# A change to a kernel

A Trainium2 kernel in raw Bass. Each change is traced through the code before it is run; then its result is given, and at the end why.

## The inputs

From the reference program:

~~~python
kernel_name = 'mk_recurrent_d1_jaxref_r4_a3bbb2'
~~~

The reference program's inputs, by name, type and shape:

~~~text
L0_attn_hidden_states: float32 [4, 1024, 512]
L0_attn_Wq: float32 [512, 2048]
L0_attn_Wk: float32 [512, 2048]
L0_attn_Wv: float32 [512, 2048]
L0_attn_Wb: float32 [512, 16]
L0_attn_bb: float32 [16]
L0_attn_Wg: float32 [512, 2048]
L0_attn_Wo: float32 [2048, 512]
L0_attn_qconv_w: float32 [2048, 4]
L0_attn_qconv_b: float32 [2048]
L0_attn_kconv_w: float32 [2048, 4]
L0_attn_kconv_b: float32 [2048]
L0_attn_qn_w: float32 [128]
L0_attn_qn_b: float32 [128]
L0_attn_kn_w: float32 [128]
L0_attn_kn_b: float32 [128]
L0_ffn_w_r: float32 [512]
L0_ffn_b_r: float32 []
L0_ffn_w1: float32 [512, 2048]
L0_ffn_b1: float32 [2048]
L0_ffn_w2: float32 [2048, 512]
L0_ffn_b2: float32 [512]
~~~

## The kernel

This version passes the check below. Parts that the changes do not touch are left out, as marked.

~~~python
from contextlib import ExitStack
import numpy as np
import concourse.bass as bass
from concourse import mybir
ALU = mybir.AluOpType
ACT = mybir.ActivationFunctionType
F32 = mybir.dt.float32
F32R = mybir.dt.float32r
I32 = mybir.dt.int32
P = 128
EPS = 1e-5
BANK = 512
class Shapes:
    def __init__(self, x, wq, wb, qn_w, w1):
        self.B, self.L, self.D = x.shape
# ... lines 16 to 19 left out
        self.KC = self.D // P
        self.NC = self.L // P
        self.HALVES = self.L // BANK
        self.SEL = self.L // 2
        self.ST = self.SEL // P
        self.N = self.B * self.H
        self.BLK = self.F // P
# ... lines 27 to 29 left out
def after(eng, sem, n):
    if isinstance(n, int) and n <= 0:
        return
    eng.wait_ge(sem, n)
# ... lines 34 to 40 left out
def row(ap, n):
    return ap[n] if isinstance(n, int) else ap[bass.ds(n, 1)].squeeze(0)
def stage_tokens(nc, s, a, scratch, keep):
    B, L, D, H, KC, NC = s.B, s.L, s.D, s.H, s.KC, s.NC
    ROUTER = 32
    with ExitStack() as ctx:
        def sb(name, shape, dt=F32):
            return ctx.enter_context(nc.sbuf_tensor("tk_" + name, shape, dt))
        def two(name, shape, dt=F32):
            return [sb(f"{name}{i}", shape, dt) for i in range(2)]
        def sem(name):
            return ctx.enter_context(nc.semaphore("tk_" + name))
# ... lines 53 to 78 left out
        S = {n: sem(n) for n in names.split()}
        x_loaded = [[sem(f"x_loaded{i}_{half}") for half in range(2)] for i in range(2)]
        w_recurrence, w_loaded = keep["w_raw"], keep["w_loaded"]
        x_rows = a["x"].rearrange("b (c p) d -> b p c d", p=P)
# ... lines 83 to 87 left out
        def _(sp):
            def load_x(par, b):
                for half in range(2):
                    chunks = slice(half * NC // 2, (half + 1) * NC // 2)
                    sp.dma_start(x_in[par][:, chunks], x_rows[b][:, chunks]).then_inc(x_loaded[par][half], 16)
            with nc.allow_non_contiguous_dma("small constants"):
                load_x(0, B - 1)
                sp.dma_start(w_raw[:, :, 0:H], a["wb"].rearrange("(k p) h -> p k h", p=P)).then_inc(S["consts_loaded"], 16)
                sp.dma_start(w_raw[:, :, ROUTER:ROUTER + 1], a["w_r"].rearrange("(k p o) -> p k o", p=P, o=1)
                             ).then_inc(S["consts_loaded"], 16)
                sp.dma_start(bias[0:H], a["bb"].rearrange("(h o) -> h o", o=1)).then_inc(S["consts_loaded"], 16)
                sp.dma_start(bias[ROUTER:ROUTER + 1], a["b_r"].rearrange("(h o) -> h o", o=1)
                             ).then_inc(S["consts_loaded"], 16)
                load_x(1, B - 2)
            for n, b, par in sequences:
# ... lines 103 to 105 left out
                elif b == 1:
                    for i in range(2):
                        for j, name in enumerate(("wq", "wk", "wv")):
                            sp.dma_start(w_recurrence[i][:, j], a[name].rearrange("(k p) n -> p k n", p=P)[:, :, i * P:(i + 1) * P]
                                         ).then_inc(w_loaded[i], 16)
# ... lines 111 to 121 left out
            for stored in ("score_stored", "decay_stored", "cum_stored"):
                sp.wait_ge(S[stored], 16 * B)
            for stored in ("hi_stored", "lo_stored"):
                sp.wait_ge(S[stored], 16 * (B - 1))
        @block.gpsimd
        def _(pool):
            nc.gpsimd.memset(minus_half[:], -0.5).then_inc(S["consts_set"], 1)
            nc.gpsimd.memset(w_hi[:].bitcast(F32), 0.0).then_inc(S["consts_set"], 1)
            nc.gpsimd.memset(w_lo[:].bitcast(F32), 0.0).then_inc(S["consts_set"], 1)
            nc.gpsimd.memset(keep["ident"][:], 0.0).then_inc(S["consts_set"], 1)
            nc.gpsimd.memset(inside[:], 1.0).then_inc(S["consts_set"], 1)
            pool.wait_ge(S["consts_set"], 5)
            nc.gpsimd.affine_select(out=keep["ident"][:], in_=keep["ident"][:], compare_op=ALU.not_equal,
                                    fill=1.0, base=0, pattern=[[-1, P]], channel_multiplier=1
                                    ).then_inc(S["consts_set"], 1)
            nc.gpsimd.memset(inside[:].rearrange("h (c t) -> h c t", t=P)[:, :, 0:1], 0.0).then_inc(S["consts_set"], 1)
# ... lines 138 to 140 left out
            pool.wait_ge(w_loaded[0], 16 * 3)
# ... lines 142 to 146 left out
        def _(act):
            act.wait_ge(S["consts_loaded"], 64)
            act.wait_ge(S["consts_set"], 3)
# ... lines 150 to 152 left out
            def normalise(n, par):
                act.wait_ge(S["shift_done"], n + 1)
                act.wait_ge(S["rstd_done"], n + 1)
                after(act, S["t_done"], KC * n)
                for c in range(NC):
                    last = nc.scalar.activation(xn[:, c], x_in[par][:, c], ACT.Identity,
                                                bias=shift[par][:, c:c + 1], scale=rstd[par][:, c:c + 1])
                last.then_inc(S["xn_done"], 1)
# ... lines 161 to 176 left out
        def _(dve):
# ... lines 178 to 207 left out
            dve.wait_ge(S["consts_set"], 7)
            for n, b, par in sequences:
# ... lines 210 to 222 left out
                nc.vector.tensor_tensor(decay[:], one_minus[:], inside[:], ALU.mult).then_inc(S["decay_done"], 1)
# ... lines 224 to 230 left out
                nc.vector.tensor_copy(keep["beta_steps"][:, :, b * H:(b + 1) * H], ps_tok[:]).then_inc(S["tok_done"], 1)
        @block.tensor
        def _(pe):
            pe.wait_ge(S["consts_set"], 6)
            for n, b, par in sequences:
# ... lines 236 to 247 left out
                for half in range(s.HALVES):
                    cols = slice(half * BANK, (half + 1) * BANK)
                    for k in range(KC):
                        nc.tensor.matmul(ps_gate[:, cols], w_hi[:, k], xt_hi[:, k, cols], start=k == 0, stop=False)
                        nc.tensor.matmul(ps_gate[:, cols], w_hi[:, k], xt_lo[:, k, cols], start=False, stop=False)
                        last = nc.tensor.matmul(ps_gate[:, cols], w_lo[:, k], xt_hi[:, k, cols],
                                                start=False, stop=k == KC - 1)
                last.then_inc(S["gate_mm"], 1)
                pe.wait_ge(S["beta_done"], n + 1)
                after(pe, S["tok_done"], n)
# ... lines 258 to 263 stand in the diff
        self.nc, self.s, self.keep = nc, s, keep
        self.x = a["x"].rearrange("b l d -> (b l) d")
        self.ids = sb("ids", [P, s.B, s.ST], I32)
        self.x_rows = sb("x_rows", [P, s.ST, s.D])
# ... lines 268 to 273 left out
        names = "ids_loaded minus_half_set x_loaded x_kept stats_done mean_done var_done rstd_done shift_done xn_done"
        self.S = {n: ctx.enter_context(nc.semaphore("kept_" + n)) for n in names.split()}
    def load_ids(self, sp, scratch):
        s = self.s
        rows = scratch["ids"].rearrange("(b h p t) o -> h p b (t o)", p=P, t=s.ST, h=s.L // s.SEL)[0]
        sp.dma_start(self.ids[:], rows).then_inc(self.S["ids_loaded"], 16)
# ... lines 280 to 291 left out
        nc, s, S = self.nc, self.s, self.S
# ... lines 293 to 312 left out
                                     ).then_inc(self.S["rstd_done"], 1)
    def shifts(self, dve, b):
        dve.wait_ge(self.S["rstd_done"], b + 1)
# ... lines 316 to 326 stand in the diff
    B, L, H, KC, NC, N = s.B, s.L, s.H, s.KC, s.NC, s.N
    TAPS = a["qconv_w"].shape[1]
    PAD = TAPS - 1
    LAG_B, LAG_C, LAG_D = 1, 2, 3
    PEELED_PAIRS = 2
    PAIRS = N // 2
    PPS = s.PAIRS_PER_SEQ
    with ExitStack() as ctx:
        def sb(name, shape, dt=F32):
            return ctx.enter_context(nc.sbuf_tensor("rc_" + name, shape, dt))
        def two(name, shape, dt=F32):
            return [sb(f"{name}{i}", shape, dt) for i in range(2)]
        def sem(name):
            return ctx.enter_context(nc.semaphore("rc_" + name))
        ident = keep["ident"]
        xt_hi, xt_lo = keep["xt_hi"], keep["xt_lo"]
# ... lines 343 to 350 stand in the diff
        k_cm = two("k_cm", [P, L])
        k_state = two("k_state", [P, NC, P])
        v_beta = two("v_beta", [P, NC, P])
        decay_all = two("decay_all", [P, L])
        cum_all = two("cum_all", [P, L])
        dmat = two("dmat", [P, NC, P])
# ... lines 357 to 359 left out
        o_sb = two("o_sb", [P, NC, P])
# ... lines 361 to 374 left out
        ps_proj = ctx.enter_context(nc.psum_tensor("rc_ps_proj", [P, 2, L], F32))
        ps_work = ctx.enter_context(nc.psum_tensor("rc_ps_work", [P, 2, L], F32))
        names = """consts_loaded consts_set v_half
            q_projected k_projected v_projected q_raw k_raw q_tap k_tap q_conv k_conv q_silu k_silu v_copied
            q_turned k_turned q_tok k_tok stats_q stats_k small_done rstd_done shift_done q_normed k_normed
# ... lines 380 to 382 left out
        S = {n: sem(n) for n in names.split()}
        S["w_split"], w_loaded = keep["w_split"], keep["w_loaded"]
        xt_loaded = [sem(f"xt_loaded{i}") for i in range(2)]
# ... lines 386 to 392 stand in the diff
        o_rows = scratch["o"].rearrange("(c p) n -> p c n", p=P)
        W_PARTS, CONV_PARTS = 3, 4
        class At:
            def __init__(self, u, par, lag=0):
# ... lines 397 to 399 left out
                self.live = not isinstance(self.i, int) or 0 <= self.i < N
        def after_step(eng, name, i, per=1, part=None):
            if isinstance(i, int):
# ... lines 403 to 405 left out
            eng.wait_ge(S[name], per * i + (per if part is None else part))
        def after_pair(eng, semaphore, pair, per=16):
            if isinstance(pair, int) and pair < 0:
                return
            eng.wait_ge(semaphore, per * pair + per)
# ... lines 411 to 423 left out
        def _(sp):
            def load_weights(pair, head):
                for par in range(2):
                    after(sp, S["w_split"], 2 * (2 * pair + par - 1))
                    for j in range(W_PARTS):
                        sp.dma_start(w_raw[par][:, j], w_views[j][:, :, bass.ds((head + par) * P, P)]
                                     ).then_inc(w_loaded[par], 16)
# ... lines 431 to 443 left out
            with nc.allow_non_contiguous_dma("per-channel constants"):
                for half in range(s.HALVES):
                    sp.sem_inc(xt_loaded[half], 32)
                for j in range(2):
                    for n, name in enumerate((("qn_w", "qn_b"), ("kn_w", "kn_b"))[j]):
                        sp.dma_start(norm[:, j, n:n + 1], a[name].rearrange("(n o) -> n o", o=1)
                                     ).then_inc(S["consts_loaded"], 16)
                sp.dma_start(score_tok[:], scratch["score"].rearrange("b (c p) -> p (b c)", p=P)
                             ).then_inc(S["consts_loaded"], 16)
                load_constants(0, 0, 0)
                with sp.Fori(0, B - 1) as b:
# ... lines 455 to 458 left out
                    for half in range(s.HALVES):
                        cols = slice(half * BANK, (half + 1) * BANK)
                        sp.wait_ge(S[("v_half", "v_projected")[half]], b * H + H)
                        for part, name in ((xt_hi, "xt_hi"), (xt_lo, "xt_lo")):
                            sp.dma_start(part[:, :, cols].bitcast(F32), row(scratch[name], b + 1)[:, :, cols]
                                         ).then_inc(xt_loaded[half], 16)
                    load_constants((b + 1) * PPS, 0, b + 1)
# ... lines 466 to 471 stand in the diff
        def _(pool):
            nc.gpsimd.memset(minus_half[:], -0.5).then_inc(S["consts_set"], 1)
            nc.gpsimd.memset(raw[0][:, 0:PAD], 0.0).then_inc(S["consts_set"], 1)
            nc.gpsimd.memset(raw[1][:, 0:PAD], 0.0).then_inc(S["consts_set"], 1)
            for c in range(NC):
                last = nc.gpsimd.tensor_copy(chunk_ident[:, c], ident[:])
            last.then_inc(S["consts_set"], 1)
            nc.gpsimd.iota(token_row[:], pattern=[[1, L]], base=0, channel_multiplier=0,
                           allow_small_or_imprecise_dtypes=True).then_inc(S["consts_set"], 1)
            nc.gpsimd.iota(token_col[:], pattern=[[0, B], [P, NC]], base=0, channel_multiplier=1,
                           allow_small_or_imprecise_dtypes=True).then_inc(S["consts_set"], 1)
            nc.gpsimd.iota(first_slot[:], pattern=[[L, B], [0, NC]], base=0, channel_multiplier=0,
                           allow_small_or_imprecise_dtypes=True).then_inc(S["consts_set"], 1)
# ... lines 485 to 492 left out
            def step(u, par):
                B_, D_, nxt = At(u, par, LAG_B), At(u, par, LAG_D), At(u, par, -1)
# ... lines 495 to 528 left out
            pool.wait_ge(S["scattered"], 16 * PAIRS)
        @block.scalar
        def _(act):
            act.wait_ge(S["consts_loaded"], 16 * 5)
            act.wait_ge(S["consts_set"], 7)
# ... lines 534 to 542 left out
            def step(u, par):
                A_, B_, C_, D_ = (At(u, par, lag) for lag in (0, LAG_B, LAG_C, LAG_D))
                proj_of = lambda pos: ps_proj[:, (par + pos) % 2]
                def ready(j, name_in, name_out, out):
# ... lines 547 to 552 left out
                    nc.scalar.activation(out[:], work(par, j), ACT.Identity,
                                         bias=norm[:, j, 1:2], scale=norm[:, j, 0:1]).then_inc(S[name_out], 1)
                def own_raw(j):
                    n = "qk"[j]
                    after_step(act, n + "_projected", A_.i)
                    after_step(act, n + "_conv", A_.i - 1, PAD)
                    nc.scalar.activation(raw[j][:, PAD:], proj_of(j), ACT.Copy).then_inc(S[n + "_raw"], 1)
                def tap(j):
                    n = "qk"[j]
# ... lines 562 to 568 stand in the diff
                    n = "qk"[j]
                    after_step(act, n + "_turned", B_.i)
                    after_step(act, n + "_back", B_.i - 1)
                    nc.scalar.activation(tok[j][:], work(par, 2 + j), ACT.Copy).then_inc(S[n + "_tok"], 1)
# ... lines 573 to 579 stand in the diff
                    silu(0)
                if A_.live:
                    own_raw(0)
                if C_.live:
                    ready(1, "k_back", "k_ready", k_cm[C_.par])
                if B_.live:
# ... lines 586 to 598 left out
                if A_.live:
                    after_step(act, "v_projected", A_.i)
                    after_step(act, "v_turned", A_.i - 2)
                    nc.scalar.activation(v_cm[par][:], proj_of(2), ACT.Copy).then_inc(S["v_copied"], 1)
                if D_.live:
# ... lines 604 to 607 left out
                    act.dma_start(o_rows[:, :, bass.ds(D_.i * P, P)], o_sb[D_.par][:]).then_inc(o_stored[D_.par], 16)
                if B_.live:
                    after_step(act, "rstd_done", B_.i)
                    after_step(act, "shift_done", B_.i)
                    for c in range(NC):
                        last = nc.scalar.activation(tok[1][:, c], tok[1][:, c], ACT.Identity,
                                                    bias=small[:, 7, 1, c:c + 1], scale=small[:, 6, 1, c:c + 1])
                    last.then_inc(S["k_normed"], 1)
# ... lines 616 to 623 stand in the diff
            dve.wait_ge(S["consts_set"], 7)
            def work(par, pos):
                return ps_work[:, (par + pos) % 2]
            def chunks(ap):
                return ap.rearrange("p (c t) -> p c t", t=P)
            def step(u, par):
                A_, B_, C_, D_ = (At(u, par, lag) for lag in (0, LAG_B, LAG_C, LAG_D))
                def convolve(j):
                    n = "qk"[j]
                    after_step(dve, n + "_raw", B_.i)
                    after_step(dve, n + "_tap", B_.i)
# ... lines 635 to 642 stand in the diff
                    after_step(dve, n + "_tok", B_.i)
                    for c in range(NC):
                        last = nc.vector.bn_stats(stats[:, j, c], tok[j][:, c])
                    last.then_inc(S["stats_" + n], 1)
                def variance():
                    m_even, q_even, m_odd, q_odd = (stats[:, :, :, n] for n in (1, 2, 4, 5))
                    after_step(dve, "stats_q", B_.i)
                    after_step(dve, "stats_k", B_.i)
                    after_step(dve, "q_normed", B_.i - 1)
                    after_step(dve, "k_normed", B_.i - 1)
# ... lines 653 to 664 left out
                def normalise():
                    after_step(dve, "rstd_done", B_.i)
                    nc.vector.scalar_tensor_tensor(out=small[:, 7], in0=small[:, 0], scalar=-0.5, in1=small[:, 6],
                                                   op0=ALU.mult, op1=ALU.mult).then_inc(S["shift_done"], 1)
                    after_step(dve, "shift_done", B_.i)
                    for c in range(NC):
                        last = nc.vector.tensor_scalar(tok[0][:, c], tok[0][:, c], small[:, 6, 0, c:c + 1],
                                                       small[:, 7, 0, c:c + 1], ALU.mult, ALU.add)
                    last.then_inc(S["q_normed"], 1)
# ... lines 674 to 676 left out
                if C_.live:
                    after_pair(dve, decay_loaded[C_.par], C_.pair)
                    after_step(dve, "scores_done", C_.i - 2)
                    nc.vector.tensor_tensor_scan(dmat[C_.par][:].rearrange("p c t -> p (c t)"), decay_all[C_.par][:],
                                                 chunk_ident[:].rearrange("p c t -> p (c t)"), 0.0,
                                                 ALU.mult, ALU.add).then_inc(S["dmat_done"], 1)
# ... lines 683 to 714 left out
                if C_.live:
# ... lines 716 to 718 left out
                    gate = keep["beta_steps"][:, :, bass.ds(C_.i, 1)].to_broadcast([P, NC, P])
# ... lines 720 to 723 left out
            def ranks(u):
# ... lines 725 to 740 left out
                nc.vector.tensor_scalar(token_id[:], token_col[:, bass.ds(u, 1)], 1.0, first_slot[:, bass.ds(u, 1)],
                                        ALU.mult, ALU.add).then_inc(S["id_done"], 1)
# ... lines 743 to 745 left out
        def _(pe):
# ... lines 747 to 752 left out
            def step(u, par):
                A_, B_, C_, D_ = (At(u, par, lag) for lag in (0, LAG_B, LAG_C, LAG_D))
                def project(pos, half):
# ... lines 756 to 763 left out
                    if pos == 0:
                        pe.wait_ge(xt_loaded[half], (A_.i // H) * 32 + 32)
                    out = ps_proj[:, (par + pos) % 2, half * BANK:(half + 1) * BANK]
                    cols = slice(half * BANK, (half + 1) * BANK)
                    for k in range(KC):
                        hi, lo = w_hi[par][:, pos, k], w_lo[par][:, pos, k]
# ... lines 770 to 788 left out
                if B_.live:
                    after_step(pe, "q_silu", B_.i)
                    after_step(pe, "q_ready", C_.i)
                    turn(work(par, 2), lambda c: act_cm[0][:, c * P:(c + 1) * P]).then_inc(S["q_turned"], 1)
                if A_.live:
                    project(1, 0)
                if B_.live:
                    after_step(pe, "k_silu", B_.i)
                    after_step(pe, "k_ready", C_.i)
                    turn(work(par, 3), lambda c: act_cm[1][:, c * P:(c + 1) * P]).then_inc(S["k_turned"], 1)
# ... lines 799 to 833 left out
                if D_.live:
# ... lines 835 to 837 left out
                    for c in range(NC):
                        out = work(par, 8)[:, c * P:(c + 1) * P]
                        last = nc.tensor.matmul(out, scores[:, c], v_beta[D_.par][:, c], start=True, stop=c == 0)
                        if c:
# ... lines 842 to 848 stand in the diff
    tag = "gt_" if gated else "ff_"
    GROUP = 4
    GROUPS = BLK // GROUP
    WIDE = GROUP * P
    with ExitStack() as ctx:
        def sb(name, shape, dt=F32):
            return ctx.enter_context(nc.sbuf_tensor(tag + name, shape, dt))
        def two(name, shape, dt=F32):
            return [sb(f"{name}{i}", shape, dt) for i in range(2)]
        def sem(name):
            return ctx.enter_context(nc.semaphore(tag + name))
        ident = keep["ident"]
        up_hi = sb("up_hi", [P, GROUPS, KC, WIDE], F32R)
# ... lines 862 to 869 stand in the diff
        wide_hi = two("wide_hi", [P, SEL], F32R)
        wide_lo = two("wide_lo", [P, SEL], F32R)
# ... lines 872 to 879 stand in the diff
            result = sb("result", [P, ST, D])
            ids_f = sb("ids_f", [P, B, ST])
            seq_shift = sb("seq_shift", [P, B, ST])
            o_ids_f = sb("o_ids_f", [P, B, ST])
        ps_up = ctx.enter_context(nc.psum_tensor(tag + "ps_up", [P, 2, SEL], F32))
        ps_turn = ctx.enter_context(nc.psum_tensor(tag + "ps_turn", [P, 2, SEL], F32))
        ps_out = ctx.enter_context(nc.psum_tensor(tag + "ps_out", [P, ST, D], F32))
        names = """consts_loaded w_hi_done w_lo_done x_turned x_hi_done x_lo_done
            up_mm wide_done wide_hi_done wide_lo_done down_mm stored"""
# ... lines 889 to 903 stand in the diff
            return isinstance(b, int) and b == B - 1
# ... lines 905 to 940 stand in the diff
                    sp.dma_start(x_rows[:], row(kept_x, b)).then_inc(S["x_loaded"], 16)
                peeled(sp, 1, B, sequence)
            if not gated:
# ... lines 944 to 950 stand in the diff
            def gather(out, source, index):
                return nc.gpsimd.indirect_dma_start(out=out, out_offset=None, in_=source,
                                                    in_offset=bass.IndirectOffsetOnAxis(ap=index, axis=0))
            def gather_o(b, g):
                if b or g > 1:
                    pool.wait_ge(S["o_turned"], BLK * b + GROUP * (g - 1))
                into = o_rows[g % 2] if gated else keep["o_rows"]
                for t in range(ST):
                    gather(into[:, t], scratch["o"].rearrange("l (g w) -> (l g) w", w=WIDE),
                           o_ids[:, g, b, t:t + 1]).then_inc(o_gathered[g % 2], 16)
            def scatter(b):
# ... lines 962 to 964 left out
                for t in range(ST):
                    nc.gpsimd.indirect_dma_start(
                        out=a["out"].rearrange("b l d -> (b l) d"),
                        out_offset=bass.IndirectOffsetOnAxis(ap=ids[:, b, t:t + 1], axis=0),
                        in_=x_rows[:, t], in_offset=None).then_inc(S["stored"], 16)
            if gated:
                for b in range(B):
                    if b:
                        gather_o(b, 0)
                    gather_o(b, 1)
                    if b:
                        scatter(b - 1)
# ... lines 977 to 979 left out
                pool.wait_ge(S["stored"], 16 * ST * B)
            else:
                nc.gpsimd.iota(seq_shift[:], pattern=[[-(L * B - 1) * GROUPS, B], [0, ST]], base=0,
                               channel_multiplier=0, allow_small_or_imprecise_dtypes=True
                               ).then_inc(S["seq_shift_set"], 1)
# ... lines 985 to 996 stand in the diff
                after(act, S["up_mm"], BLK * b)
                for k in range(KC):
                    act.wait_ge(S["x_turned"], KC * b + k + 1)
                    nc.scalar.activation(xt_hi[:, k], ps_turn[:, k % 2], ACT.Copy).then_inc(S["x_hi_done"], 1)
            def normalise(b):
                act.wait_ge(kept.S["x_loaded"], 16 * (ST * b + ST))
# ... lines 1003 to 1009 stand in the diff
                split_x(b)
                for m in range(BLK):
                    if pieces and m % GROUP == 0 and m // GROUP + 1 < GROUPS:
                        for n in range(4):
# ... lines 1014 to 1021 stand in the diff
                                             bias=b1[:, m:m + 1]).then_inc(S["wide_done"], 1)
                    act.wait_ge(S["wide_done"], BLK * b + m + 1)
                    after(act, S["down_mm"], BLK * b + m - 1)
                    nc.scalar.activation(wide_hi[m % 2][:], wide[m % 2][:], ACT.Copy).then_inc(S["wide_hi_done"], 1)
                    if not gated and m == NORM_M and not is_last(b):
                        normalise(b + 1)
                    if gated and m == SILU_M:
# ... lines 1029 to 1038 stand in the diff
            sequence(B - 1)
# ... lines 1040 to 1046 stand in the diff
                dve.wait_ge(kept.S["ids_loaded"], 16)
                nc.vector.tensor_copy(ids_f[:], ids[:]).then_inc(S["ids_f_done"], 1)
                dve.wait_ge(S["ids_f_done"], 1)
                dve.wait_ge(S["seq_shift_set"], 1)
                nc.vector.scalar_tensor_tensor(out=o_ids_f[:], in0=ids_f[:], scalar=float(B * GROUPS),
                                               in1=seq_shift[:], op0=ALU.mult, op1=ALU.add
                                               ).then_inc(S["o_ids_f_done"], 1)
                dve.wait_ge(S["o_ids_f_done"], 1)
                for g in range(GROUPS):
                    last = nc.vector.tensor_scalar(o_ids[:, g], o_ids_f[:], float(g), None, ALU.add)
                last.then_inc(S["o_ids_done"], 1)
            def finish(b):
                dve.wait_ge(S["down_mm"], BLK * b + BLK)
                if gated:
                    dve.wait_ge(S["silu_done"], b + 1)
                    for t in range(ST):
# ... lines 1063 to 1069 stand in the diff
            def plus(b):
                dve.wait_ge(S["times_done"], ST * b + ST)
                dve.wait_ge(S["x_loaded"], 16 * b + 16)
                nc.vector.tensor_tensor(x_rows[:], x_rows[:], ffn, ALU.add).then_inc(S["plus_done"], 1)
            def sequence(b, pieces=False):
                for k in range(KC):
                    dve.wait_ge(S["x_hi_done"], KC * b + k + 1)
                    nc.vector.tensor_tensor(xt_lo[:, k], ps_turn[:, k % 2], xt_hi[:, k].bitcast(F32), ALU.subtract
# ... lines 1078 to 1080 left out
                for m in range(BLK):
                    if pieces and m % GROUP == 0 and m // GROUP + 1 < GROUPS:
                        for n in range(4):
                            split_piece(4 * (m // GROUP + 1) + n)
                    if gated:
                        dve.wait_ge(S["gate_done"], BLK * b + m + 1)
# ... lines 1087 to 1093 stand in the diff
                    nc.vector.tensor_tensor(wide_lo[m % 2][:], wide[m % 2][:], wide_hi[m % 2][:].bitcast(F32),
                                            ALU.subtract).then_inc(S["wide_lo_done"], 1)
                    if gated and m == PLUS_M and not pieces:
                        plus(b - 1)
                    if not gated and not is_last(b):
                        if m == STAT_M:
# ... lines 1100 to 1115 stand in the diff
        @block.tensor
        def _(pe):
            def turn_x(b, k):
                if gated and k < 2:
                    after(pe, S["wide_done"], BLK * b + k - 1)
                else:
                    after(pe, S["x_lo_done"], KC * b + k - 1)
                for t in range(ST):
                    last = nc.tensor.transpose(ps_turn[:, k % 2, t * P:(t + 1) * P],
                                               xn_rows[:, t, k * P:(k + 1) * P], ident[:])
                last.then_inc(S["x_turned"], 1)
            def up(b, m):
                g, j = divmod(m, GROUP)
                if isinstance(b, int) and b == 0 and j % HALF_G == 0:
                    pe.wait_ge(S["w_lo_done"], 4 * g + j // HALF_G + 1)
                after(pe, S["gate_done" if gated else "wide_done"], BLK * b + m - 1)
                for k in range(KC):
# ... lines 1133 to 1135 left out
                    hi, lo = (w[:, g, k, j * P:(j + 1) * P] for w in (up_hi, up_lo))
# ... lines 1137 to 1141 left out
                if gated:
# ... lines 1143 to 1146 left out
                    else:
                        pe.wait_ge(S["wide_done"], BLK * b + m - 1)
# ... lines 1149 to 1152 left out
            def down(b, m):
                g, j = divmod(m, GROUP)
                if isinstance(b, int) and b == 0 and j % HALF_G == 0:
                    pe.wait_ge(S["w_lo_done"], 4 * g + 2 + j // HALF_G + 1)
                pe.wait_ge(S["wide_hi_done"], BLK * b + m + 1)
                pe.wait_ge(S["wide_lo_done"], BLK * b + m + 1)
                for t in range(ST):
                    if m == 0:
                        after(pe, S["times_done" if gated else "result_done"], ST * (b - 1) + t + 1)
                    cols = slice(t * P, (t + 1) * P)
                    hi, lo = wide_hi[m % 2][:, cols], wide_lo[m % 2][:, cols]
# ... lines 1164 to 1167 left out
            def sequence(b):
                if gated:
                    pe.wait_ge(keep["xn_loaded"], 16 * b + 16)
                else:
                    pe.wait_ge(kept.S["xn_done"], b + 1)
# ... lines 1173 to 1194 left out
def build(nc, a):
    s = Shapes(a["x"], a["wq"], a["wb"], a["qn_w"], a["w1"])
    def dram(name, shape, dt=F32):
        return nc.dram_tensor("scratch_" + name, shape, dt).ap()
    scratch = {
# ... lines 1200 to 1202 left out
        "decay": dram("decay", [s.N, s.L]),
        "cum": dram("cum", [s.N, s.L]),
        "o": dram("o", [s.L, s.B * s.HD]),
        "ids": dram("ids", [s.B * s.L, 1], I32),
        "kept_x": dram("kept_x", [s.B * s.SEL, s.D]),
        "kept_xn": dram("kept_xn", [s.B * s.SEL, s.D]),
        "ffn": dram("ffn", [s.B * s.SEL, s.D]),
    }
# ... lines 1211 to 1237 stand in the diff
        stage_kept_tokens(nc, s, a, scratch, keep, kept, gated=True)
def kernel(**inputs):
    import concourse.bacc as bacc
# ... lines 1241 to 1252 left out
    result = run_bass_kernel_spmd(nc, [arrays], core_ids=[0])
    return result.results[0]["out"]
~~~

## The check

Each version is built for the chip and then run in the instruction-level simulator with its race detector on. The run must end, and the outputs must be finite and agree with the reference within bounds. A version can fail by a data race, a semaphore race, a deadlock, NaN or inf, wrong values, a read of memory that it has not written, or a refusal by the build. The simulator fills memory that was never written with NaN and refuses most reads of bytes that still belong to an earlier tile.

## Change 1, to the kernel above

~~~diff
--- before.py
+++ after.py
@@ -258,6 +258,15 @@
                 for c in range(NC):
                     last = nc.tensor.transpose(ps_tok[:, c], beta[:, c * P:(c + 1) * P], keep["ident"][0:H, 0:H])
                 last.then_inc(S["tok_mm"], 1)
+def weight_piece(s, a, keep, gated, n):
+    up, down = (a["wg"], a["wo"]) if gated else (a["w1"], a["w2"])
+    g, part = divmod(n, 4)
+    first = (4 * g + 2 * (part % 2)) * P
+    place = keep["staging"][:, n % 2]
+    if part < 2:
+        return up.rearrange("(k p) n -> p k n", p=P)[:, :, first:first + 2 * P], place
+    return (down[first:first + 2 * P, :].rearrange("(m p) n -> p m n", p=P),
+            place.rearrange("p k w -> p (k w)").rearrange("p (m d) -> p m d", d=s.D))
 class KeptRows:
     def __init__(self, nc, s, a, ctx, keep):
         sb = lambda name, shape, dt=F32: ctx.enter_context(nc.sbuf_tensor("kept_" + name, shape, dt))
@@ -316,11 +325,11 @@
         self.nc.vector.scalar_tensor_tensor(out=self.shift[:], in0=self.mean_var[:, :, 0], scalar=-1.0,
                                             in1=self.rstd[:], op0=ALU.mult, op1=ALU.mult
                                             ).then_inc(self.S["shift_done"], 1)
-    def normalise(self, act, b, xn_rows):
+    def normalise(self, act, b):
         act.wait_ge(self.S["shift_done"], b + 1)
         act.wait_ge(self.S["rstd_done"], b + 1)
         for t in range(self.s.ST):
-            last = self.nc.scalar.activation(xn_rows[:, t], self.x_rows[:, t], ACT.Identity,
+            last = self.nc.scalar.activation(self.keep["xn_rows"][:, t], self.x_rows[:, t], ACT.Identity,
                                              bias=self.shift[:, t:t + 1], scale=self.rstd[:, t:t + 1])
         last.then_inc(self.S["xn_done"], 1)
 def stage_recurrence(nc, s, a, scratch, keep, kept):
@@ -343,8 +352,8 @@
         w_raw, w_hi, w_lo = keep["w_raw"], keep["w_hi"], keep["w_lo"]
         conv = two("conv", [P, 2, TAPS + 1])
         norm = sb("norm", [P, 2, 2])
-        raw = [sb("raw_q", [P, PAD + L]), sb("raw_k", [P, PAD + L])]
-        act_cm = [sb("act_q", [P, L]), sb("act_k", [P, L])]
+        raw = [keep["raw"][:, j * (PAD + L):(j + 1) * (PAD + L)] for j in range(2)]
+        act_cm = [keep["xn_rows"][:].rearrange("p t d -> p (t d)")[:, j * L:(j + 1) * L] for j in range(2)]
         tok = [sb("tok_q", [P, NC, P]), sb("tok_k", [P, NC, P])]
         v_cm = two("v_cm", [P, L])
         q_cm = two("q_cm", [P, L])
@@ -386,7 +395,7 @@
         conv_loaded = [sem(f"conv_loaded{i}") for i in range(2)]
         decay_loaded = [sem(f"decay_loaded{i}") for i in range(2)]
         cum_loaded = [sem(f"cum_loaded{i}") for i in range(2)]
-        o_stored = [sem(f"o_stored{i}") for i in range(2)]
+        o_stored = keep["o_stored"]
         w_views = [a[n].rearrange("(k p) n -> p k n", p=P) for n in ("wq", "wk", "wv")]
         conv_w = [a["qconv_w"], a["kconv_w"]]
         conv_b = [a["qconv_b"].rearrange("(n o) -> n o", o=1), a["kconv_b"].rearrange("(n o) -> n o", o=1)]
@@ -466,6 +475,11 @@
                 with sp.Fori(0, PPS - 1) as hp:
                     load_weights((B - 1) * PPS + hp + 1, hp * 2 + 2)
                     load_constants((B - 1) * PPS + hp + 1, hp * 2 + 2, B - 1)
+                sp.wait_ge(S["q_conv"], PAD * N)
+                sp.wait_ge(S["k_conv"], PAD * N)
+                for n in range(2):
+                    source, staged = weight_piece(s, a, keep, False, n)
+                    sp.dma_start(staged, source).then_inc(keep["piece_loaded"][False][n], 16)
                 sp.wait_ge(S["scattered"], 16 * PAIRS)
                 kept.load_ids(sp, scratch)
         @block.gpsimd
@@ -562,7 +576,7 @@
                     if j == 0:
                         after_pair(act, conv_loaded[par], A_.pair, 16 * CONV_PARTS)
                     after_step(act, n + "_turned", A_.i - 1)
-                    nc.scalar.activation(act_cm[j][:], proj_of(j), ACT.Identity,
+                    nc.scalar.activation(act_cm[j], proj_of(j), ACT.Identity,
                                          bias=conv[par][:, j, TAPS:TAPS + 1],
                                          scale=conv[par][:, j, PAD:TAPS]).then_inc(S[n + "_tap"], 1)
                 def tokens(j):
@@ -573,7 +587,7 @@
                 def silu(j):
                     n = "qk"[j]
                     after_step(act, n + "_conv", B_.i, PAD)
-                    nc.scalar.activation(act_cm[j][:], act_cm[j][:], ACT.Silu).then_inc(S[n + "_silu"], 1)
+                    nc.scalar.activation(act_cm[j], act_cm[j], ACT.Silu).then_inc(S[n + "_silu"], 1)
                 if C_.live:
                     ready(0, "q_back", "q_ready", q_cm[C_.par])
                 if B_.live:
@@ -616,8 +630,8 @@
             def work(par, pos):
                 return ps_work[:, (par + pos) % 2]
             steps(act, step)
-            for par in range(2):
-                act.wait_ge(o_stored[par], 16 * PAIRS)
+            act.wait_ge(S["k_turned"], N)
+            kept.normalise(act, 0)
         @block.vector
         def _(dve):
             dve.wait_ge(S["consts_loaded"], 16 * 5)
@@ -635,8 +649,8 @@
                     for t in range(PAD):
                         if t:
                             after_step(dve, n + "_conv", B_.i, PAD, t)
-                        nc.vector.scalar_tensor_tensor(out=act_cm[j][:], in0=raw[j][:, t:t + L],
-                                                       scalar=conv[B_.par][:, j, t:t + 1], in1=act_cm[j][:],
+                        nc.vector.scalar_tensor_tensor(out=act_cm[j], in0=raw[j][:, t:t + L],
+                                                       scalar=conv[B_.par][:, j, t:t + 1], in1=act_cm[j],
                                                        op0=ALU.mult, op1=ALU.add).then_inc(S[n + "_conv"], 1)
                 def statistics(j):
                     n = "qk"[j]
@@ -842,7 +856,6 @@
                             last = nc.tensor.matmul(out, q_cum[:, c * P:(c + 1) * P], states[:, c - 1],
                                                     start=False, stop=True)
                     last.then_inc(S["outputs_mm"], 1)
-            pe.wait_ge(S["consts_set"], 4)
             steps(pe, step)
 def stage_kept_tokens(nc, s, a, scratch, keep, kept, gated):
     B, L, H, KC, ST, SEL, BLK, D = s.B, s.L, s.H, s.KC, s.ST, s.SEL, s.BLK, s.D
@@ -862,8 +875,7 @@
         up_lo = sb("up_lo", [P, GROUPS, KC, WIDE], F32R)
         down_hi = sb("down_hi", [P, GROUPS, GROUP, D], F32R)
         down_lo = sb("down_lo", [P, GROUPS, GROUP, D], F32R)
-        staging = sb("staging", [P, 2, KC, WIDE // 2])
-        xn_rows, x_rows, ids = keep["xn_rows"], kept.x_rows, kept.ids
+        staging, xn_rows, x_rows, ids = keep["staging"], keep["xn_rows"], kept.x_rows, kept.ids
         xt_hi = sb("xt_hi", [P, KC, SEL], F32R)
         xt_lo = sb("xt_lo", [P, KC, SEL], F32R)
         wide = two("wide", [P, SEL])
@@ -872,8 +884,8 @@
         o_ids = keep["o_ids"]
         if gated:
             o_rows = [keep["o_rows"], sb("o_rows1", [P, ST, WIDE])]
-            gate = two("gate", [P, SEL])
-            ffn = staging[:].rearrange("p i k w -> p (i k w)").rearrange("p (t d) -> p t d", d=D)
+            gate = sb("gate", [P, SEL])
+            ffn = staging.rearrange("p i k w -> p (i k w)").rearrange("p (t d) -> p t d", d=D)
         else:
             b1 = sb("b1", [P, BLK])
             b2 = sb("b2", [P, D])
@@ -889,15 +901,13 @@
         names += """ x_loaded o_turned gate_done ffn_loaded silu_done times_done plus_done""" if gated else """
             xn_kept result_done seq_shift_set ids_f_done o_ids_f_done o_ids_done"""
         S = {n: sem(n) for n in names.split()}
-        w_loaded = [sem(f"w_loaded{i}") for i in range(2)]
+        w_loaded = keep["piece_loaded"][gated]
         o_gathered = keep["o_gathered"]
-        up_w, down_w = (a["wg"], a["wo"]) if gated else (a["w1"], a["w2"])
-        up_view = up_w.rearrange("(k p) n -> p k n", p=P)
-        down_view = down_w.rearrange("(m p) n -> p m n", p=P)
         PIECES = 4 * GROUPS
         HALF_W, HALF_G = WIDE // 2, GROUP // 2
         by_rank = lambda name: scratch[name].rearrange("(b p t) d -> b p t d", p=P, t=ST)
         ffn_rows, kept_x, kept_xn = by_rank("ffn"), by_rank("kept_x"), by_rank("kept_xn")
+        ffn_stored = keep["ffn_stored"]
         STAT_M, SHIFT_M, NORM_M = 4, 6, 9
         PLUS_M, SILU_M = 2, 13
         def is_last(b):
@@ -905,36 +915,41 @@
         def piece(n):
             g, part = divmod(n, 4)
             half = part % 2
+            staged = weight_piece(s, a, keep, gated, n)[1]
             if part < 2:
                 cols = slice(half * HALF_W, (half + 1) * HALF_W)
-                return (up_view[:, :, g * WIDE + half * HALF_W:g * WIDE + (half + 1) * HALF_W],
-                        staging[:, n % 2], up_hi[:, g, :, cols], up_lo[:, g, :, cols])
+                return staged, up_hi[:, g, :, cols], up_lo[:, g, :, cols]
             blocks = slice(half * HALF_G, (half + 1) * HALF_G)
-            staged = staging[:, n % 2].rearrange("p k w -> p (k w)").rearrange("p (m d) -> p m d", d=D)
-            return (down_view[:, g * GROUP + half * HALF_G:g * GROUP + (half + 1) * HALF_G, :],
-                    staged, down_hi[:, g, blocks], down_lo[:, g, blocks])
+            return staged, down_hi[:, g, blocks], down_lo[:, g, blocks]
         block = ctx.enter_context(nc.Block())
         @block.sync
         def _(sp):
             with nc.allow_non_contiguous_dma("per-channel constants"):
-                for n in range(PIECES):
-                    after(sp, S["w_lo_done"], n - 1)
-                    sp.dma_start(piece(n)[1], piece(n)[0]).then_inc(w_loaded[n % 2], 16)
-                    if n == 1 and not gated:
+                for n in range(2, PIECES):
+                    sp.wait_ge(S["w_lo_done"], n - 1)
+                    source, staged = weight_piece(s, a, keep, gated, n)
+                    sp.dma_start(staged, source).then_inc(w_loaded[n % 2], 16)
+                    if n == 3 and not gated:
                         sp.dma_start(b1[:], a["b1"].rearrange("(m p) -> p m", p=P)).then_inc(S["consts_loaded"], 16)
                         sp.dma_start(b2[:], a["b2"].partition_broadcast(P)).then_inc(S["consts_loaded"], 16)
                 if not gated:
+                    for n in range(2):
+                        sp.wait_ge(S["w_lo_done"], PIECES)
+                        source, staged = weight_piece(s, a, keep, True, n)
+                        sp.dma_start(staged, source).then_inc(keep["piece_loaded"][True][n], 16)
                     sp.dma_start(a["out"].rearrange("b l d -> (b l) d"),
                                  a["x"].rearrange("b l d -> (b l) d")).then_inc(keep["out_copied"], 16)
                 def sequence(b):
                     if not gated:
                         sp.wait_ge(S["result_done"], ST * b + ST)
-                        sp.dma_start(row(ffn_rows, b), result[:]).then_inc(S["stored"], 16)
+                        sp.dma_start(row(ffn_rows, b), result[:]).then_inc(ffn_stored, 16)
                         return
                     if not (isinstance(b, int) and b == 0):
                         sp.wait_ge(S["x_turned"], KC * b)
                         sp.dma_start(xn_rows[:], row(kept_xn, b)).then_inc(keep["xn_loaded"], 16)
                     sp.wait_ge(S["w_lo_done"], PIECES)
+                    if isinstance(b, int) and b == 0:
+                        sp.wait_ge(ffn_stored, 16 * B)
                     after(sp, S["plus_done"], b)
                     sp.dma_start(ffn, row(ffn_rows, b)).then_inc(S["ffn_loaded"], 16)
                     after(sp, S["stored"], 16 * ST * b)
@@ -944,7 +959,6 @@
                 sp.wait_ge(S["x_turned"], KC * B)
                 sp.wait_ge(S["xn_kept"], 16 * B)
                 sp.dma_start(xn_rows[:], kept_xn[0]).then_inc(keep["xn_loaded"], 16)
-                sp.wait_ge(S["stored"], 16 * B)
                 sp.wait_ge(kept.S["x_kept"], 16 * B)
         @block.gpsimd
         def _(pool):
@@ -985,12 +999,14 @@
                 for b in range(1, B):
                     kept.gather(pool, b)
                     kept.rstd_of(pool, b)
+                for stored in keep["o_stored"]:
+                    pool.wait_ge(stored, 16 * (s.N // 2))
                 pool.wait_ge(S["o_ids_done"], 1)
                 gather_o(0, 0)
         @block.scalar
         def _(act):
             def split_piece(n):
-                _, staged, hi, _ = piece(n)
+                staged, hi, _ = piece(n)
                 act.wait_ge(w_loaded[n % 2], 16 * (n // 2 + 1))
                 nc.scalar.activation(hi, staged, ACT.Copy).then_inc(S["w_hi_done"], 1)
             def split_x(b):
@@ -1003,7 +1019,9 @@
                 act.dma_start(row(kept_x, b), x_rows[:]).then_inc(kept.S["x_kept"], 16)
                 after(act, S["x_turned"], KC * b)
                 after(act, S["xn_kept"], 16 * b)
-                kept.normalise(act, b, xn_rows)
+                kept.normalise(act, b)
+                keep_normalised(b)
+            def keep_normalised(b):
                 act.wait_ge(kept.S["xn_done"], b + 1)
                 act.dma_start(row(kept_xn, b), xn_rows[:]).then_inc(S["xn_kept"], 16)
             def sequence(b, pieces=False):
@@ -1014,8 +1032,8 @@
                             split_piece(4 * (m // GROUP + 1) + n)
                     act.wait_ge(S["up_mm"], BLK * b + m + 1)
                     if gated:
-                        after(act, S["wide_done"], BLK * b + m - 1)
-                        nc.scalar.activation(gate[m % 2][:], ps_up[:, m % 2], ACT.Silu).then_inc(S["gate_done"], 1)
+                        after(act, S["wide_done"], BLK * b + m)
+                        nc.scalar.activation(gate[:], ps_up[:, m % 2], ACT.Silu).then_inc(S["gate_done"], 1)
                     else:
                         after(act, S["wide_lo_done"], BLK * b + m - 1)
                         nc.scalar.activation(wide[m % 2][:], ps_up[:, m % 2], ACT.Gelu_apprx_tanh,
@@ -1029,10 +1047,12 @@
                         act.wait_ge(S["ffn_loaded"], 16 * b + 16)
                         nc.scalar.activation(ffn, ffn, ACT.Silu).then_inc(S["silu_done"], 1)
             if not gated:
-                normalise(0)
-                act.wait_ge(S["consts_loaded"], 32)
+                act.dma_start(kept_x[0], x_rows[:]).then_inc(kept.S["x_kept"], 16)
+                keep_normalised(0)
             for n in range(4):
                 split_piece(n)
+            if not gated:
+                act.wait_ge(S["consts_loaded"], 32)
             sequence(0, True)
             with act.Fori(1, B - 1) as b:
                 sequence(b)
@@ -1040,7 +1060,7 @@
         @block.vector
         def _(dve):
             def split_piece(n):
-                _, staged, hi, lo = piece(n)
+                staged, hi, lo = piece(n)
                 dve.wait_ge(S["w_hi_done"], n + 1)
                 nc.vector.tensor_tensor(lo, staged, hi.bitcast(F32), ALU.subtract).then_inc(S["w_lo_done"], 1)
             def o_indices():
@@ -1063,7 +1083,7 @@
                         nc.vector.tensor_tensor(ffn[:, t], ps_out[:, t], ffn[:, t], ALU.mult
                                                 ).then_inc(S["times_done"], 1)
                 else:
-                    after(dve, S["stored"], 16 * b)
+                    after(dve, ffn_stored, 16 * b)
                     for t in range(ST):
                         nc.vector.tensor_tensor(result[:, t], ps_out[:, t], b2[:], ALU.add
                                                 ).then_inc(S["result_done"], 1)
@@ -1087,7 +1107,7 @@
                         dve.wait_ge(S["o_turned"], BLK * b + m + 1)
                         after(dve, S["wide_hi_done"], BLK * b + m - 1)
                         after(dve, S["wide_lo_done"], BLK * b + m - 1)
-                        nc.vector.tensor_tensor(wide[m % 2][:], ps_turn[:, m % 2], gate[m % 2][:], ALU.mult
+                        nc.vector.tensor_tensor(wide[m % 2][:], ps_turn[:, m % 2], gate[:], ALU.mult
                                                 ).then_inc(S["wide_done"], 1)
                     dve.wait_ge(S["wide_hi_done"], BLK * b + m + 1)
                     after(dve, S["down_mm"], BLK * b + m - 1)
@@ -1100,16 +1120,16 @@
                             kept.statistics(dve, b + 1)
                         if m == SHIFT_M:
                             kept.shifts(dve, b + 1)
+            for n in range(4):
+                split_piece(n)
             if not gated:
                 dve.wait_ge(S["consts_loaded"], 32)
-            for n in range(4):
-                split_piece(n)
             sequence(0, True)
+            if not gated:
+                o_indices()
             with dve.Fori(1, B - 1) as b:
                 sequence(b)
             sequence(B - 1)
-            if not gated:
-                o_indices()
             finish(B - 1)
             if gated:
                 plus(B - 1)
@@ -1211,27 +1231,34 @@
     with ExitStack() as ctx:
         keep = {
             "ident": ctx.enter_context(nc.sbuf_tensor("ident", [P, P], F32)),
-            "beta_steps": ctx.enter_context(nc.sbuf_tensor("beta_steps", [P, s.NC, s.N], F32)),
             "carrier_dve": ctx.enter_context(nc.semaphore("carrier_dve")),
             "carrier_pe": ctx.enter_context(nc.semaphore("carrier_pe")),
             "carrier_sp": ctx.enter_context(nc.semaphore("carrier_sp")),
             "carrier_pool": ctx.enter_context(nc.semaphore("carrier_pool")),
             "w_loaded": [ctx.enter_context(nc.semaphore(f"w_loaded{i}")) for i in range(2)],
             "w_split": ctx.enter_context(nc.semaphore("w_split")),
+            "piece_loaded": [[ctx.enter_context(nc.semaphore(f"piece_loaded{stage}_{i}")) for i in range(2)]
+                             for stage in (3, 4)],
+            "o_stored": [ctx.enter_context(nc.semaphore(f"o_stored{i}")) for i in range(2)],
+            "ffn_stored": ctx.enter_context(nc.semaphore("ffn_stored")),
             "xn_loaded": ctx.enter_context(nc.semaphore("xn_loaded")),
             "o_gathered": [ctx.enter_context(nc.semaphore(f"o_gathered{i}")) for i in range(2)],
             "out_copied": ctx.enter_context(nc.semaphore("out_copied")),
         }
         kept = KeptRows(nc, s, a, ctx, keep)
+        raw_width = s.L + a["qconv_w"].shape[1] - 1
+        keep["raw"] = ctx.enter_context(nc.sbuf_tensor("raw", [P, 2 * raw_width], F32))
+        keep["staging"] = keep["raw"][:, 0:2 * s.L].rearrange("p (i k w) -> p i k w", i=2, k=s.KC)
+        keep["xn_rows"] = ctx.enter_context(nc.sbuf_tensor("xn_rows", [P, s.ST, s.D], F32))
         with ExitStack() as first_stages:
             for part in ("xt_hi", "xt_lo"):
                 keep[part] = first_stages.enter_context(nc.sbuf_tensor(part, [P, s.KC, s.L], F32R))
+            keep["beta_steps"] = first_stages.enter_context(nc.sbuf_tensor("beta_steps", [P, s.NC, s.N], F32))
             for part, dt in (("w_raw", F32), ("w_hi", F32R), ("w_lo", F32R)):
                 keep[part] = [first_stages.enter_context(nc.sbuf_tensor(f"{part}{i}", [P, 3, s.KC, P], dt))
                               for i in range(2)]
             stage_tokens(nc, s, a, scratch, keep)
             stage_recurrence(nc, s, a, scratch, keep, kept)
-        keep["xn_rows"] = ctx.enter_context(nc.sbuf_tensor("xn_rows", [P, s.ST, s.D], F32))
         keep["o_rows"] = ctx.enter_context(nc.sbuf_tensor("o_rows", [P, s.ST, s.D], F32))
         keep["o_ids"] = ctx.enter_context(nc.sbuf_tensor("o_ids", [P, s.HD // s.D, s.B, s.ST], I32))
         stage_kept_tokens(nc, s, a, scratch, keep, kept, gated=False)
~~~

### Trace

1. Hunks in order.
 - `weight_piece`: returns a DRAM view and half of `keep["staging"]`.
 - `KeptRows.normalise`: now writes `self.keep["xn_rows"]`.
 - Recurrence: `raw` becomes a view of `keep["raw"]`, `act_cm` a view of `xn_rows`, and `o_stored` comes from `keep`.
 - Recurrence SP: preloads pieces 0 and 1 after `q_conv` and `k_conv`.
 - `[:]` dropped on `act_cm` in tap, silu and convolve.
 - Recurrence ACT: the final `o_stored` waits go; a wait on `k_turned` and `kept.normalise(act, 0)` come in.
 - Recurrence PE: `consts_set` wait removed.
 - Kept stage: `staging` shared, one `gate`, `w_loaded` from `piece_loaded[gated]`, `ffn_stored` from `keep`, SP loop from 2, gated pieces preloaded, final `stored` wait removed.
 - Pool: `o_stored` waits before `gather_o(0, 0)`.
 - ACT and DVE: order of constants, splits and `o_indices` changed.
 - `build`: new semaphores and buffers; `beta_steps` moves to the first stages.

2. Shapes. `ps_proj` and `ps_work`, [P, 2, L] each, fill 16 KiB at L = 1024. The two names for `half` need HALVES = 2, which also gives L = 1024, so ST = 4 and SEL = 512. `ps_out` [P, 4, D] beside two 4 KiB tensors fits D = 512, KC = 4. `xn_rows` holds 4·512 = 2048 floats = 2L, so both `act_cm` views fit. `staging` covers 2L = 2048 = 2·4·256. For n = 3, `first` is 2P = 256, the same rows as the old half = 1, g = 0. The view arithmetic agrees.

3. Does the preload overwrite live `raw`? Piece 0 covers floats 0..1023 and piece 1 covers 1024..2047, touching both raw views. The readers are the convolutions, which add PAD per head. `sp.wait_ge(S["q_conv"], PAD * N)` and its `k_conv` twin admit the DMA only after the last of them. Writes by `own_raw` precede those through `_raw`. Closed. The later scatter needs nothing that SP issues after this point, so no cycle appears.

4. Does `kept.normalise(act, 0)` overwrite `act_cm` under PE? The last reader is `turn(work(par, 3), ...)`, which increments `k_turned`; the q turn precedes it on PE. `act.wait_ge(S["k_turned"], N)` covers both, since the Trainium skill (TensorE) says matmuls complete in program order. `rstd_done` and `shift_done` at 1 order its inputs. The calls producing them for sequence 0 are in left-out lines, but the earlier stage-3 call used the same two waits. PE's removed wait at 4 covered `minus_half`, `raw` and `chunk_ident`; no printed PE line reads these, and `ident` was completed in stage 1.

5. Piece pipeline, non-gated. Pieces 0 and 1 bring each `piece_loaded` to 16, so `split_piece(0)` and `(1)` pass `16 * (n // 2 + 1)`. SP n = 2 waits `w_lo_done` ≥ 1, n = 3 waits ≥ 2, then loads `b1` and `b2`. ACT and DVE now wait for constants after four splits. Had that wait stayed first, SP would have been stuck at n = 2; the move closes it. Middle trip n = 8 waits for 7, that is piece 6, its slot's last user. Gated preload waits `w_lo_done` ≥ PIECES. Closed.

6. Single `gate`. For m = 5, ACT waits `wide_done` ≥ BLK·b+5, so the DVE product for m = 4 has finished reading `gate`. DVE then waits for `gate_done`. For b = 0, m = 0 the `after` skips, with no earlier user. PE's up waits `gate_done` from m−2, so there is no cycle.

7. `o_indices` moved after `sequence(0, True)`: it needs `ids_loaded` and `seq_shift_set`, both produced early; Pool waits `o_ids_done` before the gather. Closed.

8. The removed SP wait. The stage-3 store is `sp.dma_start(row(ffn_rows, b), result[:]).then_inc(ffn_stored, 16)`. For b = B−1 it is issued at the tail. SP then waits `x_turned`, `xn_kept` and `x_kept`; none of these counts this store. The old `sp.wait_ge(S["stored"], 16 * B)` did. DRAM side: stage 4 has `sp.wait_ge(ffn_stored, 16 * B)` before loading `ffn`, so read-after-write on `ffn_rows` is closed.

9. SBUF side: who next writes the bytes of `result`? It belongs to the stage's `ExitStack` and is released at the end of stage 3. Stage 4 allocates the same common tensors in the same order, then diverges. With offsets from the first divergent tensor and taking BLK = 16 for illustration, stage 3 has `b1` 0..64, `b2` 64..2112, `result` 2112..10304. Stage 4 has `o_rows1` 0..8192, `gate` 8192..10240. Allocation in stack order therefore puts `o_rows1` over most of `result`, padding and the exact BLK aside.

10. First write to `o_rows1`: Pool at b = 0 runs `gather_o(b, 1)`. Its guard `if b or g > 1:` is false for b = 0, g = 1, so four indirect DMAs go out with no wait at all. `into = o_rows[1]` is `o_rows1`. The `ffn_stored` wait is on SP, placed after `w_lo_done` ≥ PIECES, and does not hold Pool. The store runs on the SP queue and the gather on the Pool queue. The Trainium skill (DMA) says that nothing orders two DMAs except the completion semaphore. The block end may join the engines, but an engine join is not a DMA completion; whether `nc.Block` drains DMAs is not printed. The explicit tail waits on stores in stage 1 suggest it does not.

11. The same pattern stands at the end of the recurrence. `act.dma_start(o_rows..., o_sb[D_.par][:])` for the last two heads is no longer waited inside the stage. `o_sb` is released there, and stage 3 allocates large tensors such as `up_hi` over the freed space. The first waits on `o_stored` are Pool's, after the b ≥ 1 gathers; ACT's `split_piece(0)` writes `up_hi` without them. The DRAM read in `gather_o(0, 0)` is covered; reuse of the `o_sb` bytes is not. Here exact offsets are unprinted, so this one is less certain.

12. Space: stage 3 gains 24 bytes from `raw` and loses `beta_steps`; stages 1 and 2 gain no total that can be formed. The new semaphores are few.

13. Weighing. Arithmetic, piece counts and deadlock checks close. Two removed waits protected SBUF reuse as well as DRAM data, and their replacements guard only DRAM. The earliest candidate is `o_sb` under stage-3 weights; the best located is the last `result` store against the unguarded `gather_o(0, 1)`, issued shortly after it. The forecast is a data race, with a pass left open if the block end orders outstanding DMAs.

Verdict before the run: it fails with a data race (chance of passing: 32 in 100).

### Result

The version failed with a data race.

~~~text
RaceCondition: Single-core race (core 0)
WRITE(ff_wide0) without proper synchronization with prior op READ(rc_o_sb0) that updates o_stored0 to 512, but this WRITE only waited on o_stored0 >= 496. The prior op is SDMA packets on HWDGE queue of Activation (qActDynamicHW) engines 0,1,2,3,4,5,6,7,8,9,10,11,12,13,14,15 (#190 on engine 0).
Prior Instruction I-1534 : ACT DMACopy wait:S[rc_outputs_done]>=63 out=[dt.float32@scratch_o_set+7936:[[8192, 128], [1048576, 8], [1, 128]]] in=[dt.float32@rc_o_sb0_set:[[1024, 128], [128, 8], [1, 128]]] queue=qActDynamicHW mode=Copy oob_is_err=True cce_op=AluOpType.bypass single_packet=False ant_dge_precooked=True  update:S[o_stored0]+=16
Current Instruction I-3498 : ACT Activation wait:S[ff_up_mm]>=1 out=[dt.float32@ff_wide0_set:[[512, 128], [1, 512]]] in=[dt.float32@ff_ps_up_set:[[1024, 128], [1, 512]], dt.float32@ff_b1_set:[[16, 128], [1, 1]], 1, 0] func=ActivationFunctionType.Gelu_apprx_tanh  update:S[ff_wide_done]++1
Prior Instruction Traceback:
  File 
~~~

## Trying a fix

Step 11 found it: the store that takes o_stored0 to 512 still reads rc_o_sb0 when ACT's Gelu writes ff_wide0, with only 496 waited. Tail waits must cover both o_stored semaphores. Step 10's unwaited last result store has the same slip and is mended too.

~~~diff
--- before.py
+++ after.py
@@ -633,4 +633,6 @@
             act.wait_ge(S["k_turned"], N)
             kept.normalise(act, 0)
+            for stored in o_stored:
+                act.wait_ge(stored, 16 * PAIRS)
         @block.vector
         def _(dve):
@@ -960,4 +962,5 @@
                 sp.wait_ge(S["xn_kept"], 16 * B)
                 sp.dma_start(xn_rows[:], kept_xn[0]).then_inc(keep["xn_loaded"], 16)
+                sp.wait_ge(ffn_stored, 16 * B)
                 sp.wait_ge(kept.S["x_kept"], 16 * B)
         @block.gpsimd
~~~

ACT now leaves the recurrence only after both o_sb buffers have been read, and SP leaves stage 3 only after the last result store, so both releases are covered for every engine that writes next. The counts match the issued stores, and neither wait needs later work, so no cycle arises. The remaining risk is a hidden fault in the shared staging, the moved buffers or left-out lines; a pass is likely. Chance of passing: 82 in 100.

The patched version passed the check.

The run confirms the two tail waits together; it was not run on a chip, and the second hunk is not proven alone. The patch cures the reported reuse but gives up overlap of the last stores with the next stage. Stage 4's `ffn_stored` wait now repeats SP's tail wait, and Pool's `o_stored` waits repeat ACT's if the block end joins the engines. "Tail waits must cover both" is too strong: waits before the reusing writes could serve. "Every engine that writes next" assumes a block-end join, which is not printed. "Still reads" should be "may still read": the message reports a missing order.

## Why change 1 failed

The Trainium skill (DMA) gives the rule: only the full completion count shows that a DMA is done, so ACT's having issued the store does not free its source. Before the change, ACT's `act.wait_ge(o_stored[par], 16 * PAIRS)` protected these bytes.

A chip has the same hole: a late store could send Gelu output into head 62's columns of `scratch_o`. The long gap makes that unlikely, but nothing printed forbids it.

The trace in hindsight. The forecast was right, and step 11 decided it. It picked `up_hi` as the overwriter, a guess at unprinted offsets; the message names the first `wide` buffer instead. Step 13 ranked the `result` store under `gather_o(0, 1)` as best located, but the report was of the other pair. That second hole is likely real: the patched version closes it, and no run names it. Step 9's illustrative BLK = 16 agrees with the message's `ff_b1` row of 16. Step 10 puts its DMA rule too widely: within one ring a later packet's write does come after an earlier packet's read. The store and the gather are on different queues, so its conclusion stands. The 24 bytes in step 12 assume four taps, the second dimension of `L0_attn_qconv_w`. The doubt over the block end is settled for the checker: it did not order the store. Steps 3 to 7, on the shared buffers and the waits' counts, are borne out by the passing run.

To carry over. When a stage's final wait on an outgoing DMA is moved to a later reader of the DRAM data, check also who next writes the SBUF source bytes once they are freed, and whether that write is ordered after the full count, by the engine's own wait or through another's.
